# A change to a kernel

A Trainium2 kernel in raw Bass. Each change is traced through the code before it is run; then its result is given, and at the end why.

## The inputs

From the reference program:

~~~python
kernel_name = 'mk_adaln_ffn_d1_seqx_r4_6548fc'
_drawn_inputs = setup_inputs
def setup_inputs(seed: int=0):
    np.random.seed(seed)
    _w = jnp.asarray
    def _rec_inputs():
        import jax
        import jax.numpy as jnp
        _rk = jax.random.key(seed)
        x = -0.000125 + 0.9999 * jax.random.normal(jax.random.fold_in(_rk, 1), (2, 1024, 256), jnp.float32)
        _lenS = 1024 - jax.random.randint(jax.random.fold_in(_rk, 7), (2,), 0, max(1, 1024 // 4) + 1, jnp.int32)
        _lenS2 = 1024 - jax.random.randint(jax.random.fold_in(_rk, 8), (2,), 0, max(1, 1024 // 4) + 1, jnp.int32)
        cond_512 = 0.00782532 + 1.00527 * jax.random.normal(jax.random.fold_in(_rk, 11), (2, 128), jnp.float32)
        return (x, cond_512)
    x, cond_512 = _rec_inputs()
    def _L0_cond_setup():
        import jax, jax.numpy as jnp
        import numpy as np
        IN_DIM = 256
        OUT_DIM = 256
        MU_DIM = 128
        K = 30
        key = jax.random.key(seed)
        k1, k2, k3, k4, k5 = jax.random.split(key, 5)
        B, S = (16, 512)
        x = jax.random.normal(k1, (B, S, IN_DIM), dtype=jnp.float32)
        mu = jax.random.normal(k2, (B, MU_DIM), dtype=jnp.float32)
        W_dec = jax.random.normal(k3, (MU_DIM, (IN_DIM + 1) * K), dtype=jnp.float32) / np.sqrt(MU_DIM)
        b_dec = jax.random.normal(k4, ((IN_DIM + 1) * K,), dtype=jnp.float32) * 0.01
        V = jax.random.normal(k5, (K, OUT_DIM), dtype=jnp.float32) / np.sqrt(K)
        return {'x': x, 'mu': mu, 'W_dec': W_dec, 'b_dec': b_dec, 'V': V}
    _L0_cond_all = _L0_cond_setup()
    _L0_cond_in = {k: v for k, v in _L0_cond_all.items() if k in ('W_dec', 'b_dec', 'V')}
    del _L0_cond_all
    def _L0_ffn_setup():
        import jax, jax.numpy as jnp
        import numpy as np
        E = 8
        K = 2
        D = 256
        H = 256
        B, T = (2, 256)
        key = jax.random.key(seed)
        ks = jax.random.split(key, 6)
        s = 0.02
        return {'x': jax.random.normal(ks[0], (B, T, D), dtype=jnp.float32), 'gate_w': jax.random.normal(ks[1], (E, D), dtype=jnp.float32) * s, 'lb_bias': jnp.zeros((E,), dtype=jnp.float32), 'w1': jax.random.normal(ks[2], (E, H, D), dtype=jnp.float32) * s, 'w2': jax.random.normal(ks[3], (E, D, H), dtype=jnp.float32) * s, 'cfc': jax.random.normal(ks[4], (H, D), dtype=jnp.float32) * s, 'cproj': jax.random.normal(ks[5], (D, H), dtype=jnp.float32) * s}
    _L0_ffn_all = _L0_ffn_setup()
    _L0_ffn_in = {k: v for k, v in _L0_ffn_all.items() if k in ('gate_w', 'lb_bias', 'w1', 'w2', 'cfc', 'cproj')}
    del _L0_ffn_all
    return {'x': x, 'cond_512': cond_512, 'L0_cond_W_dec': _L0_cond_in['W_dec'], 'L0_cond_b_dec': _L0_cond_in['b_dec'], 'L0_cond_V': _L0_cond_in['V'], 'L0_ffn_gate_w': _L0_ffn_in['gate_w'], 'L0_ffn_lb_bias': _L0_ffn_in['lb_bias'], 'L0_ffn_w1': _L0_ffn_in['w1'], 'L0_ffn_w2': _L0_ffn_in['w2'], 'L0_ffn_cfc': _L0_ffn_in['cfc'], 'L0_ffn_cproj': _L0_ffn_in['cproj']}
def setup_inputs(seed=0):
    import zlib
    import numpy as np
    out = dict(_drawn_inputs(seed))
    spreads = {'L0_ffn_lb_bias': (0.0, 0.294)}
    factors = {'L0_cond_b_dec': 2.934}
    for name, (base, spread) in spreads.items():
        noise = np.random.default_rng([zlib.crc32(name.encode()), seed]).standard_normal(out[name].shape)
        drawn = base * np.exp(spread * noise) if base else spread * noise
        out[name] = jnp.asarray(drawn.astype(out[name].dtype))
    for name, factor in factors.items():
        out[name] = (out[name] * factor).astype(out[name].dtype)
    return out
~~~

## The kernel

This version passes the check below. Parts that the changes do not touch are left out, as marked.

~~~python
from contextlib import ExitStack
import concourse.bass as bass
from concourse import mybir
F32 = mybir.dt.float32
F32R = mybir.dt.float32r
F16 = mybir.dt.float16
I32 = mybir.dt.int32
ALU = mybir.AluOpType
ACT = mybir.ActivationFunctionType
X_AXIS = mybir.AxisListType.X
P = 128
BATCH, SEQ, D = 2, 1024, 256
N = BATCH * SEQ
E, H = 8, 256
MU, RANK = 128, 30
KD = D // P
CH = 512
NC = N // CH
CT = CH // P
G = 2
GN = N // G
GJ = GN // P
GC = NC // G
GT = (2 * GN + E * (P - 1)) // P
NT = G * GT
NQ = NT // 2
RING = 3
WCH = 6
WK = RANK // WCH
STAGE = 4
EW = KD * H + KD * D
BIG = 3.0e38
_WIDTHS = [("mu", BATCH), ("b_main", KD * RANK), ("gate", KD * E), ("lb", E), ("rank_score", E),
# ... lines 34 to 38 left out
PACK = _at
F16_TRI, F16_ONES, F16_IOTA, F16_TILE, F16_PACK = 0, P, 2 * P, 3 * P, 3 * P + GT + GT % 2
def build_moe(nc, small, small16, wdec, xT, xrows, experts, out):
    rows_dram = [nc.dram_tensor(f"cond_rows{g}", (GN, D), F32, kind="Internal").ap() for g in range(G)]
    y_dram = [nc.dram_tensor(f"expert_rows{g}", ((GT + 1) * P, D), F32, kind="Internal").ap() for g in range(G)]
# ... lines 44 to 46 left out
    with ExitStack() as ctx:
        def sb(name, shape, dt=F32):
            return ctx.enter_context(nc.sbuf_tensor(name, shape, dt))
        def sem(name):
            return ctx.enter_context(nc.semaphore(name))
# ... lines 52 to 82 left out
        slot = sb("slot", [P, 2, GJ])
# ... lines 84 to 101 left out
        at += RING * 2 * D
        y_sb = wreg[:, at:at + RING * 2 * D].rearrange("p (r t d) -> p r t d", r=RING, t=2)
        fin_xo = xo[:, :, :, :].rearrange("p c k n -> p (c k n)")
        fin_at = N // P * D
        fin_fit = (RANK * (D + 1) - fin_at) // (2 * D)
        def fin(g, j, c):
            if g == 0:
                return fin_xo[:, (2 * j + c) * D:(2 * j + c + 1) * D]
            if j < fin_fit:
                return wreg[:, fin_at + (2 * j + c) * D:fin_at + (2 * j + c + 1) * D]
            return orow[:, j - fin_fit, c, :]
        def col(name, rows=P):
            return pack[0:rows, COL[name][0]:COL[name][1]]
        tri = pack16[:, F16_TRI:F16_TRI + P]
        ones = pack16[:, F16_ONES:F16_ONES + P]
# ... lines 117 to 119 left out
        bank = [ctx.enter_context(nc.psum_tensor(f"bank{i}", [P, 512], F32)) for i in range(8)]
        route_ps = bank[0:2]
        pair_ps = bank[2:4]
        cond_ps = bank[4:8]
        x_ps, z_ps, ht_ps, y_ps = bank[4:8]
        out_ps = bank[6:8]
        small_loaded = sem("small_loaded")
# ... lines 127 to 131 left out
        gathered = [sem(f"gathered{r}") for r in range(RING)]
        y_written = [sem(f"y_written{r}") for r in range(RING)]
        edge_written = sem("edge_written")
        fin_loaded = [sem(f"fin_loaded{j}") for j in range(GJ)]
# ... lines 136 to 146 left out
        xt_done = sem("xt_done")
        z_done = sem("z_done")
        htr_done = sem("htr_done")
        yps_done = sem("yps_done")
        x_hi = sem("x_hi")
        gate_hi = sem("gate_hi")
# ... lines 153 to 160 left out
        ht_hi = sem("ht_hi")
        y_copied = sem("y_copied")
        sigmoid_done = sem("sigmoid_done")
        x_lo = sem("x_lo")
        gate_lo = sem("gate_lo")
        u_ready = sem("u_ready")
        cw_lo = sem("cw_lo")
        bias_ready = sem("bias_ready")
        o_ready = sem("o_ready")
        o_lo = sem("o_lo")
        route_step = sem("route_step")
        lg_ready = sem("lg_ready")
        mask_ready = sem("mask_ready")
        onehot_ready = sem("onehot_ready")
        token_ready = sem("token_ready")
        squared = sem("squared")
        sh_lo = sem("sh_lo")
        xs_lo = sem("xs_lo")
        ht_lo = sem("ht_lo")
        acc_ready = sem("acc_ready")
        half_ready = sem("half_ready")
        out_ready = sem("out_ready")
        x_lo_pool = sem("x_lo_pool")
        w_lo = sem("w_lo")
        DVE_X = 2
        GAP = 2
        LAST = NQ - 1
        LOOPS = (NQ - 2 - 3) // RING
        PEELED = range(2 + RING * LOOPS, NQ)
        BOUNDARY = (GT - 1) // 2
        assert GT % 2 == 1 and 0 < LOOPS and NT % 2 == 0 and GJ * 2 * 256 == NC * KD * CH
        block = ctx.enter_context(nc.Block())
        @block.sync
        def _(sp):
            sp.dma_start(pack[:, :], small).then_inc(small_loaded, 16)
            sp.dma_start(pack16[:, :], small16).then_inc(small_loaded, 16)
            width = WK * (D + 1)
            for i in range(WCH):
                if i == WCH - 1:
                    sp.dma_start(xo[:, 0, :, :], xT[0]).then_inc(x_loaded[0], 16)
                sp.dma_start(wreg[:, i * width:(i + 1) * width],
                             wdec[:, i * width:(i + 1) * width]).then_inc(wdec_loaded[i], 16)
            for c in range(1, NC):
                sp.dma_start(xo[:, c, :, :], xT[c]).then_inc(x_loaded[c], 16)
            sp.wait_ge(decoded, 1)
            for n in range(E + 1):
                if n >= STAGE:
                    sp.wait_ge(w_hi, n - STAGE + 1)
                    sp.wait_ge(w_lo, n - STAGE + 1)
                e = (n + E) % (E + 1)
                sp.dma_start(stage[:, n % STAGE, :], experts[e]).then_inc(stage_loaded[n % STAGE], 16)
            sp.wait_ge(w_hi, E + 1)
            sp.wait_ge(w_lo, E + 1)
            sp.dma_start(acc, xrows_v).then_inc(xrows_loaded, 16)
            def write_y(g, q, r, n, written=None):
                sp.wait_ge(y_copied, n)
                sp.dma_start(y_v[g][bass.ds(q - g * BOUNDARY, 1)].rearrange("a p t d -> p (a t) d"),
                             y_sb[:, r, :, :]).then_inc(y_written[r] if written is None else written, 16)
            def write_all(g, first, end):
                loops = (end - first) // RING
                with sp.Fori(0, loops) as i:
                    for u in range(RING):
                        write_y(g, RING * i + (first + u), (first + u) % RING, RING * i + (first + u + 1))
                for q in range(first + RING * loops, end):
                    write_y(g, q, q % RING, q + 1)
            write_all(0, 0, BOUNDARY)
            write_y(1, BOUNDARY, BOUNDARY % RING, BOUNDARY + 1, edge_written)
            sp.wait_ge(edge_written, 16)
            write_y(0, BOUNDARY, BOUNDARY % RING, BOUNDARY + 1)
            write_all(1, BOUNDARY + 1, NQ)
            for g in range(G):
                for j in range(GJ):
                    sp.wait_ge(out_ready, g * GJ + j + 1)
                    t0 = (g * GJ + j) * P
                    sp.dma_start(out[t0:t0 + P, :], fin(g, j, 1)).then_inc(out_written, 16)
            sp.wait_ge(out_written, 16 * G * GJ)
        @block.gpsimd
        def _(pool):
            for c in range(DVE_X, NC):
                pool.wait_ge(x_hi, c + 1)
                nc.gpsimd.tensor_tensor(xo_lo[:, c, :, :], xo[:, c, :, :], xo_hi[:, c, :, :].bitcast(F32),
                                        ALU.subtract).then_inc(x_lo_pool, 1)
            for n in range(E + 1):
                e = (n + E) % (E + 1)
                pool.wait_ge(w_hi, n + 1)
                nc.gpsimd.tensor_tensor(w_hl[:, e, 1, :], stage[:, n % STAGE, :], w_hl[:, e, 0, :].bitcast(F32),
                                        ALU.subtract).then_inc(w_lo, 1)
            def writes(r, pairs):
                return 16 * len(range(r, pairs, RING))
            def gather_y(g, j):
                for c in range(2):
                    nc.gpsimd.indirect_dma_start(
                        out=fin(g, j, c), out_offset=None, in_=y_dram[g],
                        in_offset=bass.IndirectOffsetOnAxis(ap=slot_i[:, g, c, j:j + 1], axis=0),
                    ).then_inc(fin_loaded[j], 16)
            pending = [(0, j) for j in range(GJ)]
            for q in range(NQ):
                for t in range(2):
                    s = 2 * q + t
                    g = s // GT
                    if s % GT == 0:
                        pool.wait_ge(token_ready, g + 1)
                        for r in range(2):
                            pool.wait_ge(rows_written[g][r], 16 * (GJ // 4))
                    if t == 0 and q >= RING:
                        pool.wait_ge(xt_done, q - RING + 1)
                    nc.gpsimd.indirect_dma_start(
                        out=xs[:, q % RING, t, :], out_offset=None, in_=rows_dram[g],
                        in_offset=bass.IndirectOffsetOnAxis(ap=token_of[:, s:s + 1], axis=0),
                    ).then_inc(gathered[q % RING], 16)
                if q >= BOUNDARY + 6 and pending:
                    if pending[0] == (0, 0):
                        for r in range(RING):
                            pool.wait_ge(y_written[r], writes(r, BOUNDARY + 1))
                        pool.wait_ge(token_done, G)
                        pool.wait_ge(rows_done, G * GJ // 2)
                        pool.wait_ge(o_lo, NC)
                    for _ in range(2):
                        if pending:
                            gather_y(*pending.pop(0))
            while pending:
                gather_y(*pending.pop(0))
            for r in range(RING):
                pool.wait_ge(y_written[r], writes(r, NQ))
            for j in range(GJ):
                gather_y(1, j)
        @block.tensor
        def _(pe):
            mm = nc.tensor.matmul
            def split_product(dst, terms):
                last = None
                for n, ((s_hi, s_lo), (m_hi, m_lo)) in enumerate(terms):
                    mm(dst, s_hi, m_hi, start=(n == 0), stop=False)
                    mm(dst, s_hi, m_lo, start=False, stop=False)
                    last = mm(dst, s_lo, m_hi, start=False, stop=(n == len(terms) - 1))
                return last
            pe.wait_ge(small_loaded, 32)
            u_ps = route_ps[0][:, 0:KD * RANK * BATCH].rearrange("p (h k b) -> p h k b", h=KD, b=BATCH)
# ... lines 299 to 358 left out
            def rows(g):
                for n in range(g * GJ // 2, (g + 1) * GJ // 2):
                    if n < 2:
                        pe.wait_ge(cw_lo, n + 1)
                    else:
                        pe.wait_ge(rows_copied, n - 1)
                    for t in range(2):
                        c, tt = (2 * n + t) // CT, (2 * n + t) % CT
                        for k in range(KD):
                            last = nc.tensor.transpose(pair_ps[n % 2][:, t * D + k * P:t * D + (k + 1) * P],
                                                       xo[:, c, k, tt * P:(tt + 1) * P], ident)
                    last.then_inc(rows_done, 1)
            def counts(g):
                pe.wait_ge(mask_ready, g + 1)
                cnt = route_ps[g][:, 0:GJ * E]
                flat = mask16[:, g, :, :].rearrange("p j e -> p (j e)")
                mm(cnt, tri, flat, start=True, stop=False)
                for j in range(GJ - 1):
                    later = GJ - 1 - j
                    mm(route_ps[g][:, (j + 1) * E:GJ * E].rearrange("p (j e) -> p j e", e=E), ones,
                       mask16[:, g, j:j + 1, :].to_broadcast([P, later, E]),
                       start=False, stop=(j == GJ - 2))
                mm(route_ps[g][:, GJ * E:(GJ + 1) * E], ones, msum16[:, g, :],
                   start=True, stop=True).then_inc(counts_done, 1)
            def tokens(g):
                for n in range(2 * GJ):
                    pe.wait_ge(onehot_ready, g * (2 * GJ + 1) + n + 2)
                    last = mm(route_ps[g][:, 0:GT], oh_lane[:, n, :], oh_token[:, n, :],
                              start=(n == 0), stop=(n == 2 * GJ - 1))
                last.then_inc(token_done, 1)
            def w_part(e, part, layer, k, m=None):
                lo = layer * KD * H + k * D
                return w_hl[:, e, part, lo:lo + D] if m is None else w_hl[:, e, part, lo + m * P:lo + (m + 1) * P]
            def shared_first(c):
                if c == 0:
                    pe.wait_ge(w_hi, 1)
                    pe.wait_ge(w_lo, 1)
                pe.wait_ge(o_lo, c + 1)
                for m in range(KD):
                    n = KD * c + m
                    if n < 2:
                        pe.wait_ge(rows_copied, G * GJ // 2)
                    else:
                        pe.wait_ge(squared, (n - 1) if n < KD * GAP + 2 else (n - 1) + NQ)
                    terms = [((w_part(E, 0, 0, k, m), w_part(E, 1, 0, k, m)),
                              (xo_hi[:, c, k, :], xo_lo[:, c, k, :])) for k in range(KD)]
                    split_product(pair_ps[n % 2][:, :], terms).then_inc(sh1_done, 1)
            def shared_second(c):
                pe.wait_ge(sh_hi, KD * (c + 1))
                pe.wait_ge(sh_lo, KD * (c + 1))
                for v in range(2):
                    n = 2 * c + v
                    if n < 2:
                        pe.wait_ge(o_ready, KD * NC)
                    elif n in (2 * GAP, 2 * GAP + 1):
                        pe.wait_ge(ht_lo, NQ)
                        pe.wait_ge(y_copied, NQ)
                    else:
                        pe.wait_ge(acc_ready, n - 1)
                    for t in range(2):
                        at_ = (2 * v + t) * P
                        terms = [((sh_hl[:, 0, k, at_:at_ + P], sh_hl[:, 1, k, at_:at_ + P]),
                                  (w_part(E, 0, 1, k), w_part(E, 1, 1, k))) for k in range(KD)]
                        last = split_product(out_ps[n % 2][:, t * D:(t + 1) * D], terms)
                    last.then_inc(sh2_done, 1)
# ... lines 424 to 432 left out
            shared_first(0)
            tokens(0)
            shared_second(0)
            counts(1)
            shared_first(1)
            tokens(1)
            shared_second(1)
            def expert_of(s):
                return pe.value_load(owner[0:1, bass.ds(s, 1)], min_val=0, max_val=E - 1)
            def dyn_w(e, part, layer, k):
                lo = layer * KD * H + k * D
                return w_hl[:, bass.ds(e, 1), part, lo:lo + D]
            def transpose_x(r, n_gathered):
                pe.wait_ge(gathered[r], 32 * n_gathered)
                for t in range(2):
                    for k in range(KD):
                        last = nc.tensor.transpose(x_ps[:, (t * KD + k) * P:(t * KD + k + 1) * P],
                                                   xs[:, r, t, k * P:(k + 1) * P], ident)
                last.then_inc(xt_done, 1)
            def first_layer(experts_, q):
                pe.wait_ge(xs_lo, q + 1)
                pe.wait_ge(squared, KD * GAP + q)
                for t in range(2):
                    terms = [((xs_hl[:, 0, t, k, :], xs_hl[:, 1, t, k, :]),
                              (dyn_w(experts_[t], 0, 0, k), dyn_w(experts_[t], 1, 0, k))) for k in range(KD)]
                    last = split_product(z_ps[:, t * H:(t + 1) * H], terms)
                last.then_inc(z_done, 1)
            def second_layer(experts_, q, y_free):
                pe.wait_ge(ht_lo, q + 1)
                if y_free is not None:
                    pe.wait_ge(y_copied, y_free)
                for t in range(2):
                    terms = [((ht_hl[:, 0, t, k, :], ht_hl[:, 1, t, k, :]),
                              (dyn_w(experts_[t], 0, 1, k), dyn_w(experts_[t], 1, 1, k))) for k in range(KD)]
                    last = split_product(y_ps[:, t * D:(t + 1) * D], terms)
                last.then_inc(yps_done, 1)
            def transpose_h(q):
                pe.wait_ge(squared, KD * GAP + q + 1)
                for t in range(2):
                    for k in range(KD):
                        last = nc.tensor.transpose(ht_ps[:, (t * KD + k) * P:(t * KD + k + 1) * P],
                                                   hid[:, t * H + k * P:t * H + (k + 1) * P], ident)
                last.then_inc(htr_done, 1)
            pe.wait_ge(w_lo, E + 1)
            pe.wait_ge(o_ready, KD * NC)
            pe.wait_ge(acc_ready, 2 * GAP)
            transpose_x(0, 1)
            for q in (0, 1):
                first_layer([expert_of(2 * q + t) for t in range(2)], q)
                transpose_x((q + 1) % RING, 1)
                if q == 1:
                    second_layer([expert_of(t) for t in range(2)], 0, None)
                transpose_h(q)
            with pe.Fori(0, LOOPS) as i:
                for u in range(RING):
                    q = RING * i + (2 + u)
                    now = [expert_of(2 * RING * i + (4 + 2 * u + t)) for t in range(2)]
                    before = [expert_of(2 * RING * i + (2 + 2 * u + t)) for t in range(2)]
                    first_layer(now, q)
                    transpose_x((u + 3) % RING, i + ((3 + u) // RING + 1))
                    second_layer(before, RING * i + (1 + u), RING * i + (1 + u))
                    transpose_h(q)
            for q in PEELED:
                first_layer([expert_of(2 * q + t) for t in range(2)], q)
                if q < LAST:
                    transpose_x((q + 1) % RING, (q + 1) // RING + 1)
                second_layer([expert_of(2 * q - 2 + t) for t in range(2)], q - 1, q - 1)
                transpose_h(q)
            second_layer([expert_of(2 * LAST + t) for t in range(2)], LAST, LAST)
            for c in range(GAP, NC):
                shared_first(c)
                shared_second(c)
        @block.scalar
        def _(act):
            copy = nc.scalar.activation
            def split_x(c):
                act.wait_ge(x_loaded[c], 16)
                copy(xo_hi[:, c, :, :], xo[:, c, :, :], ACT.Copy).then_inc(x_hi, 1)
            def split_w(n):
                e = (n + E) % (E + 1)
                act.wait_ge(stage_loaded[n % STAGE], 16 * (n // STAGE + 1))
                copy(w_hl[:, e, 0, :], stage[:, n % STAGE, :], ACT.Copy).then_inc(w_hi, 1)
            def split_o(c):
                act.wait_ge(o_ready, KD * (c + 1))
                copy(xo_hi[:, c, :, :], xo[:, c, :, :], ACT.Copy).then_inc(o_hi, 1)
            def copy_rows(n):
                g = 2 * n // GJ
                act.wait_ge(rows_done, n + 1)
                if n >= 2:
                    act.wait_ge(rows_written[2 * (n - 2) // GJ][n % 2], 16 * ((n - 2) % (GJ // 2) // 2 + 1))
                copy(orow[:, n % 2, :, :], pair_ps[n % 2][:, :].rearrange("p (t d) -> p t d", d=D),
                     ACT.Copy).then_inc(rows_copied, 1)
                act.wait_ge(rows_copied, n + 1)
                act.dma_start(rows_v[g][n % (GJ // 2)], orow[:, n % 2, :, :]).then_inc(rows_written[g][n % 2], 16)
            def relu_unit(ps, produced, n_produced, n_squared):
                act.wait_ge(produced, n_produced)
                if n_squared is not None:
                    act.wait_ge(squared, n_squared)
                copy(relu[:, :], ps[:, :], ACT.Relu).then_inc(relu_done, 1)
            def split_shared(c, m, n):
                act.wait_ge(squared, n + 1)
                if c >= 1:
                    act.wait_ge(sh2_done, 2 * c)
                copy(sh_hl[:, 0, m, :], hid[:, :], ACT.Copy).then_inc(sh_hi, 1)
            act.wait_ge(small_loaded, 32)
            copy(gate_hl[:, :, :, 0], col("gate").rearrange("p (k e) -> p k e", e=E), ACT.Copy).then_inc(gate_hi, 1)
            split_x(0)
            act.wait_ge(ut_done, 1)
            copy(ut_sb[:, :], route_ps[1][0:RANK, 0:BATCH * D], ACT.Copy).then_inc(ut_copied, 1)
            for b in range(BATCH):
                act.wait_ge(param_done, b + 2)
                copy(cw_hl[:, b, 0, :], pair_ps[b][:, :], ACT.Copy).then_inc(cw_hi, 1)
            for c in range(1, NC):
                split_x(c)
# ... lines 547 to 549 left out
                for _ in range(1):
                    split_w(w_n)
                    w_n += 1
            split_o(GC)
            for n in range(GJ // 2):
                copy_rows(n)
            for c in range(GC + 1, NC):
                split_w(w_n)
                w_n += 1
                split_o(c)
            for n in range(GJ // 2, GJ):
                copy_rows(n)
            act.wait_ge(lg_ready, 1)
            copy(gate_s[:, 0, :], lg[:, 0, :, :].rearrange("p j e -> p (j e)"), ACT.Sigmoid).then_inc(sigmoid_done, 1)
            for c in range(GAP):
                for m in range(KD):
                    n = KD * c + m
                    relu_unit(pair_ps[n % 2], sh1_done, n + 1, n if n else None)
                    split_shared(c, m, n)
                    if w_n <= E:
                        split_w(w_n)
                        w_n += 1
            while w_n <= E:
                split_w(w_n)
                w_n += 1
            act.wait_ge(lg_ready, 2)
            copy(gate_s[:, 1, :], lg[:, 1, :, :].rearrange("p j e -> p (j e)"), ACT.Sigmoid).then_inc(sigmoid_done, 1)
            def split_xs(q, n_first):
                act.wait_ge(xt_done, q + 1)
                if n_first is not None:
                    act.wait_ge(z_done, n_first)
                copy(xs_hl[:, 0, :, :, :].rearrange("p t k n -> p (t k n)"), x_ps[:, :], ACT.Copy).then_inc(xs_hi, 1)
            def split_ht(q, n_second):
                act.wait_ge(htr_done, q + 1)
                if n_second is not None:
                    act.wait_ge(yps_done, n_second)
                copy(ht_hl[:, 0, :, :, :].rearrange("p t k n -> p (t k n)"), ht_ps[:, :], ACT.Copy).then_inc(ht_hi, 1)
            def copy_y(q, r, n_written):
                act.wait_ge(yps_done, q + 1)
                if n_written is not None:
                    act.wait_ge(y_written[r], 16 * n_written)
                copy(y_sb[:, r, :, :].rearrange("p t d -> p (t d)"), y_ps[:, :], ACT.Copy).then_inc(y_copied, 1)
            UNITS = KD * GAP
            split_xs(0, None)
            for q in (0, 1):
                relu_unit(z_ps, z_done, q + 1, UNITS + q)
                split_xs(q + 1, q + 1)
                if q == 1:
                    copy_y(0, 0, None)
                split_ht(q, q if q else None)
            with act.Fori(0, LOOPS) as i:
                for u in range(RING):
                    q = RING * i + (2 + u)
                    relu_unit(z_ps, z_done, RING * i + (3 + u), RING * i + (UNITS + 2 + u))
                    split_xs(RING * i + (3 + u), RING * i + (3 + u))
                    copy_y(RING * i + (1 + u), (1 + u) % RING, i + (1 + u) // RING if u == 2 else i)
                    split_ht(q, RING * i + (2 + u))
            for q in PEELED:
                relu_unit(z_ps, z_done, q + 1, UNITS + q)
                if q < LAST:
                    split_xs(q + 1, q + 1)
                copy_y(q - 1, (q - 1) % RING, (q - 1) // RING)
                split_ht(q, q)
            copy_y(LAST, LAST % RING, LAST // RING)
            for c in range(GAP, NC):
                for m in range(KD):
                    n = KD * c + m
                    relu_unit(pair_ps[n % 2], sh1_done, n + 1, n + NQ)
                    split_shared(c, m, n + NQ)
        @block.vector
        def _(dve):
            tt, ts, stt, red = (nc.vector.tensor_tensor, nc.vector.tensor_scalar,
                                nc.vector.scalar_tensor_tensor, nc.vector.tensor_reduce)
            steps = [0]
            def step(ins):
                ins.then_inc(route_step, 1)
                steps[0] += 1
                dve.wait_ge(route_step, steps[0])
            def split_x(c):
                dve.wait_ge(x_hi, c + 1)
                tt(xo_lo[:, c, :, :], xo[:, c, :, :], xo_hi[:, c, :, :].bitcast(F32), ALU.subtract).then_inc(x_lo, 1)
            def add_bias(c):
                b = c * CH // SEQ
                for m in range(KD):
                    dve.wait_ge(cond_done, KD * c + KD)
                    ts(xo[:, c, m, :], cond_ps[(KD * c + m) % 4][:, :], bias[:, m, b:b + 1], None,
                       ALU.add).then_inc(o_ready, 1)
            def split_o(c):
                dve.wait_ge(o_hi, c + 1)
                tt(xo_lo[:, c, :, :], xo[:, c, :, :], xo_hi[:, c, :, :].bitcast(F32), ALU.subtract).then_inc(o_lo, 1)
            def choose(g):
                dve.wait_ge(logits_done, g + 1)
                red(lg[:, g, :, :], route_ps[g][:, 0:GJ * 2 * E].rearrange("p (j e s) -> p j e s", e=E, s=2),
                    X_AXIS, ALU.add).then_inc(lg_ready, 1)
                dve.wait_ge(lg_ready, g + 1)
                step(tt(biased[:, 0, :, :], lg[:, g, :, :],
                        col("lb").unsqueeze(1).to_broadcast([P, GJ, E]), ALU.add))
# ... lines 647 to 658 left out
                step(tt(mask16[:, g, :, :], sel[:, g, 0, :, :], sel[:, g, 1, :, :], ALU.add))
                with nc.allow_low_precision(reason="sums of at most 8 ones are exact in float16"):
                    red(msum16[:, g, :], mask16[:, g, :, :].rearrange("p j e -> p e j"), X_AXIS,
                        ALU.add).then_inc(mask_ready, 1)
            def place(g):
                dve.wait_ge(counts_done, g + 1)
                step(ts(ntile_i[:, :], route_ps[g][:, GJ * E:(GJ + 1) * E], 1.0 / P,
                        (P - 1) / P - (P - 1) / (2 * P), ALU.mult, ALU.add))
# ... lines 667 to 673 left out
                step(tt(picked[:, :, :, :].rearrange("p c j e -> p c (j e)"),
                        sel[:, g, :, :, :].rearrange("p c j e -> p c (j e)"),
                        slot_e[:, :, :].rearrange("p j e -> p (j e)").unsqueeze(1).to_broadcast([P, 2, GJ * E]),
                        ALU.mult))
                step(red(slot[:, :, :], picked[:, :, :, :], X_AXIS, ALU.add))
                step(ts(tile_i[:, :, :], slot[:, :, :], 1.0 / P, -(P - 1) / (2 * P), ALU.mult, ALU.add))
                step(nc.vector.tensor_copy(tile_f[:, :, :], tile_i[:, :, :]))
                step(stt(lane_f[:, :, :], tile_f[:, :, :], -float(P), slot[:, :, :], ALU.mult, ALU.add))
                if g:
                    dve.wait_ge(token_done, g)
                step(tt(oh_tile[:, :, :], iota_tile.unsqueeze(1).to_broadcast([P, 2 * GJ, GT]),
                        tile_f[:, :, :].rearrange("p c j -> p (c j)").unsqueeze(2).to_broadcast([P, 2 * GJ, GT]),
# ... lines 686 to 690 left out
                for n in range(2 * GJ):
                    ts(oh_lane[:, n, :], iota_lane, lane_f[:, n // GJ, n % GJ:n % GJ + 1], None,
                       ALU.is_equal).then_inc(onehot_ready, 1)
                step(tt(owner_cmp[:, :, :],
                        pack[0:1, COL["tile_no"][0]:COL["tile_no"][1]].unsqueeze(2).to_broadcast([1, GT, E]),
                        scan[0:1, 3, 4:].unsqueeze(1).to_broadcast([1, GT, E]), ALU.is_ge))
                step(red(owner_f[:, :], owner_cmp[:, :, :], X_AXIS, ALU.add))
                step(ts(owner[:, g * GT:(g + 1) * GT], owner_f[:, :], float(E - 1), None, ALU.min))
                step(ts(slot_i[:, g, :, :], slot[:, :, :], float(g * P), None, ALU.add))
                dve.wait_ge(token_done, g + 1)
                nc.vector.tensor_copy(token_of[:, g * GT:(g + 1) * GT], route_ps[g][:, 0:GT]).then_inc(token_ready, 1)
            def weights(g):
                dve.wait_ge(sigmoid_done, g + 1)
                step(tt(picked[:, :, :, :].rearrange("p c j e -> p c (j e)"),
                        sel[:, g, :, :, :].rearrange("p c j e -> p c (j e)"),
                        gate_s[:, g, :].unsqueeze(1).to_broadcast([P, 2, GJ * E]), ALU.mult))
                step(red(wgt[:, g, :, :], picked[:, :, :, :], X_AXIS, ALU.add))
                step(tt(wsum[:, :], wgt[:, g, 0, :], wgt[:, g, 1, :], ALU.add))
                step(ts(wsum[:, :], wsum[:, :], 1e-6, None, ALU.add))
                step(nc.vector.reciprocal(wsum[:, :], wsum[:, :]))
                step(tt(wgt[:, g, :, :], wgt[:, g, :, :], wsum[:, :].unsqueeze(1).to_broadcast([P, 2, GJ]), ALU.mult))
            def square(ps, n, n_free, free):
                dve.wait_ge(relu_done, n + 1)
                if free is not None:
                    dve.wait_ge(free, n_free)
                stt(hid[:, :], ps[:, :], 0.0, relu[:, :], ALU.max, ALU.mult).then_inc(squared, 1)
            def shared_unit(c, m, n, n_free, free):
                square(pair_ps[(KD * c + m) % 2], n, n_free, free)
                dve.wait_ge(sh_hi, KD * c + m + 1)
                tt(sh_hl[:, 1, m, :], hid[:, :], sh_hl[:, 0, m, :].bitcast(F32), ALU.subtract).then_inc(sh_lo, 1)
            def add_shared(n):
                dve.wait_ge(xrows_loaded, 16)
                dve.wait_ge(sh2_done, n + 1)
                tt(acc[:, 2 * n:2 * n + 2, :], out_ps[n % 2][:, :].rearrange("p (t d) -> p t d", d=D),
                   acc[:, 2 * n:2 * n + 2, :], ALU.add).then_inc(acc_ready, 1)
            dve.wait_ge(small_loaded, 32)
            dve.wait_ge(gate_hi, 1)
            tt(gate_hl[:, :, :, 1], col("gate").rearrange("p (k e) -> p k e", e=E),
               gate_hl[:, :, :, 0].bitcast(F32), ALU.subtract).then_inc(gate_lo, 1)
            step(nc.vector.memset(scan[:, :, :], 0.0))
            split_x(0)
            dve.wait_ge(decoded, 1)
            tt(u_sb[:, :, :, :].rearrange("p b h k -> p b (h k)"),
               route_ps[0][:, 0:KD * RANK * BATCH].rearrange("p (hk b) -> p b hk", b=BATCH),
               col("b_main").unsqueeze(1).to_broadcast([P, BATCH, KD * RANK]), ALU.add).then_inc(u_ready, 1)
            ts(u_last[:, :], route_ps[1][0:RANK, 0:BATCH], col("b_last", RANK), None, ALU.add).then_inc(u_ready, 1)
            dve.wait_ge(param_done, 1)
            nc.vector.tensor_copy(bias[:, :, :], cond_ps[0][:, 0:KD * BATCH].rearrange("p (m b) -> p m b", b=BATCH))\
                .then_inc(bias_ready, 1)
            for b in range(BATCH):
                dve.wait_ge(cw_hi, b + 1)
                tt(cw_hl[:, b, 1, :], pair_ps[b][:, :], cw_hl[:, b, 0, :].bitcast(F32), ALU.subtract)\
                    .then_inc(cw_lo, 1)
            for c in range(1, DVE_X):
                split_x(c)
            dve.wait_ge(bias_ready, 1)
            for c in range(GC + 1):
                add_bias(c)
                split_o(c)
            choose(0)
            for c in range(GC + 1, NC):
                add_bias(c)
                split_o(c)
            place(0)
            weights(0)
            choose(1)
            UNITS = KD * GAP
            for c in range(GAP):
                for m in range(KD):
                    n = KD * c + m
                    shared_unit(c, m, n, n, sh_lo if n else None)
            place(1)
            weights(1)
            for n in range(2 * GAP):
                add_shared(n)
            def split_xs(q):
                dve.wait_ge(xs_hi, q)
                tt(xs_hl[:, 1, :, :, :].rearrange("p t k n -> p (t k n)"), x_ps[:, :],
                   xs_hl[:, 0, :, :, :].rearrange("p t k n -> p (t k n)").bitcast(F32), ALU.subtract)\
                    .then_inc(xs_lo, 1)
            def split_ht(q):
                dve.wait_ge(ht_hi, q)
                tt(ht_hl[:, 1, :, :, :].rearrange("p t k n -> p (t k n)"), ht_ps[:, :],
                   ht_hl[:, 0, :, :, :].rearrange("p t k n -> p (t k n)").bitcast(F32), ALU.subtract)\
                    .then_inc(ht_lo, 1)
            split_xs(1)
            for q in (0, 1):
                square(z_ps, UNITS + q, q if q else UNITS, htr_done if q else sh_lo)
                split_xs(q + 2)
                split_ht(q + 1)
            with dve.Fori(0, LOOPS) as i:
                for u in range(RING):
                    square(z_ps, RING * i + (UNITS + 2 + u), RING * i + (2 + u), htr_done)
                    split_xs(RING * i + (4 + u))
                    split_ht(RING * i + (3 + u))
            for q in PEELED:
                square(z_ps, UNITS + q, q, htr_done)
                if q < LAST:
                    split_xs(q + 2)
                split_ht(q + 1)
            def combine(g, j):
                dve.wait_ge(fin_loaded[j], 32 * (g + 1))
                stt(fin(g, j, 0), fin(g, j, 0), wgt[:, g, 0, j:j + 1], acc[:, g * GJ + j, :],
                    ALU.mult, ALU.add).then_inc(half_ready, 1)
                dve.wait_ge(half_ready, g * GJ + j + 1)
                stt(fin(g, j, 1), fin(g, j, 1), wgt[:, g, 1, j:j + 1], fin(g, j, 0),
                    ALU.mult, ALU.add).then_inc(out_ready, 1)
            done = 0
            for c in range(GAP, NC):
                for m in range(KD):
                    n = KD * c + m
                    shared_unit(c, m, n + NQ, NQ if n == UNITS else n, htr_done if n == UNITS else sh_lo)
                    for _ in range(GJ // (KD * (NC - GAP))):
                        combine(0, done)
                        done += 1
                add_shared(2 * c)
                add_shared(2 * c + 1)
            for j in range(GJ):
                if j % 2 == 0:
                    dve.wait_ge(acc_ready, GJ // 2 + j // 2 + 1)
                combine(1, j)
def kernel(x, cond_512, L0_cond_W_dec, L0_cond_b_dec, L0_cond_V, L0_ffn_gate_w, L0_ffn_lb_bias,
           L0_ffn_w1, L0_ffn_w2, L0_ffn_cfc, L0_ffn_cproj):
    import numpy as np
    import concourse.bacc as bacc
    from concourse.bass_utils import run_bass_kernel_spmd
    def arr(a):
        return np.asarray(a)
    rows = arr(x).reshape(N, D)
    x_t = np.ascontiguousarray(rows.T.reshape(KD, P, NC, CH).transpose(2, 1, 0, 3))
# ... lines 821 to 823 left out
    def put(name, a):
        small[0:a.shape[0], COL[name][0]:COL[name][1]] = a
# ... lines 826 to 829 left out
    put("lb", np.tile(arr(L0_ffn_lb_bias), (P, 1)))
    put("V", arr(L0_cond_V))
    put("rank_score", np.tile(np.arange(E, 0, -1, dtype=np.float32), (P, 1)))
    put("token", (np.arange(GJ)[None, :] * P + np.arange(P)[:, None]).astype(np.float32))
    put("tile_no", np.tile(np.arange(GT, dtype=np.float32), (P, 1)))
    put("ident", np.eye(P, dtype=np.float32))
# ... lines 836 to 840 left out
    def halves(w):
        return w.T.reshape(KD, P, -1).transpose(1, 0, 2).reshape(P, -1)
    first = [arr(L0_ffn_w1)[e] for e in range(E)] + [arr(L0_ffn_cfc)]
    second = [arr(L0_ffn_w2)[e] for e in range(E)] + [arr(L0_ffn_cproj)]
# ... lines 845 to 848 left out
    args = [nc.dram_tensor(k, a.shape, mybir.dt.from_np(a.dtype), kind="ExternalInput").ap()
            for k, a in arrays.items()]
    out = nc.dram_tensor("out_dram", (N, D), F32, kind="ExternalOutput").ap()
    build_moe(nc, *args, out)
    r = run_bass_kernel_spmd(nc, [arrays], core_ids=[0])
    return r.results[0]["out_dram"].reshape(BATCH, SEQ, D)
~~~

## The check

Each version is built for the chip and then run in the instruction-level simulator with its race detector on. The run must end, and the outputs must be finite and agree with the reference within bounds. A version can fail by a data race, a semaphore race, a deadlock, NaN or inf, wrong values, a read of memory that it has not written, or a refusal by the build. The simulator fills memory that was never written with NaN and refuses most reads of bytes that still belong to an earlier tile.

## Change 1, to the kernel above

~~~diff
--- before.py
+++ after.py
@@ -185,10 +185,23 @@
         DVE_X = 2
         GAP = 2
         LAST = NQ - 1
-        LOOPS = (NQ - 2 - 3) // RING
-        PEELED = range(2 + RING * LOOPS, NQ)
+        HEAD = 2 + RING
+        LOOPS = (NQ - HEAD - 1) // RING
+        TAIL = range(HEAD + RING * LOOPS, NQ)
         BOUNDARY = (GT - 1) // 2
         assert GT % 2 == 1 and 0 < LOOPS and NT % 2 == 0 and GJ * 2 * 256 == NC * KD * CH
+        def for_pairs(engine, body):
+            for q in range(HEAD):
+                body(q, q % RING, q // RING)
+            with engine.Fori(0, LOOPS) as i:
+                for q0 in range(HEAD, HEAD + RING):
+                    body(RING * i + q0, q0 % RING, i + q0 // RING)
+            for q in TAIL:
+                body(q, q % RING, q // RING)
+        def is_first(q):
+            return isinstance(q, int) and q == 0
+        def is_last(q):
+            return isinstance(q, int) and q == LAST
         block = ctx.enter_context(nc.Block())
         @block.sync
         def _(sp):
@@ -457,10 +470,10 @@
                               (dyn_w(experts_[t], 0, 0, k), dyn_w(experts_[t], 1, 0, k))) for k in range(KD)]
                     last = split_product(z_ps[:, t * H:(t + 1) * H], terms)
                 last.then_inc(z_done, 1)
-            def second_layer(experts_, q, y_free):
+            def second_layer(experts_, q):
                 pe.wait_ge(ht_lo, q + 1)
-                if y_free is not None:
-                    pe.wait_ge(y_copied, y_free)
+                if not is_first(q):
+                    pe.wait_ge(y_copied, q)
                 for t in range(2):
                     terms = [((ht_hl[:, 0, t, k, :], ht_hl[:, 1, t, k, :]),
                               (dyn_w(experts_[t], 0, 1, k), dyn_w(experts_[t], 1, 1, k))) for k in range(KD)]
@@ -477,28 +490,15 @@
             pe.wait_ge(o_ready, KD * NC)
             pe.wait_ge(acc_ready, 2 * GAP)
             transpose_x(0, 1)
-            for q in (0, 1):
+            def tile_pair(q, slot, turn):
                 first_layer([expert_of(2 * q + t) for t in range(2)], q)
-                transpose_x((q + 1) % RING, 1)
-                if q == 1:
-                    second_layer([expert_of(t) for t in range(2)], 0, None)
+                if not is_last(q):
+                    transpose_x((slot + 1) % RING, turn + (slot + 1) // RING + 1)
+                if not is_first(q):
+                    second_layer([expert_of(2 * (q - 1) + t) for t in range(2)], q - 1)
                 transpose_h(q)
-            with pe.Fori(0, LOOPS) as i:
-                for u in range(RING):
-                    q = RING * i + (2 + u)
-                    now = [expert_of(2 * RING * i + (4 + 2 * u + t)) for t in range(2)]
-                    before = [expert_of(2 * RING * i + (2 + 2 * u + t)) for t in range(2)]
-                    first_layer(now, q)
-                    transpose_x((u + 3) % RING, i + ((3 + u) // RING + 1))
-                    second_layer(before, RING * i + (1 + u), RING * i + (1 + u))
-                    transpose_h(q)
-            for q in PEELED:
-                first_layer([expert_of(2 * q + t) for t in range(2)], q)
-                if q < LAST:
-                    transpose_x((q + 1) % RING, (q + 1) // RING + 1)
-                second_layer([expert_of(2 * q - 2 + t) for t in range(2)], q - 1, q - 1)
-                transpose_h(q)
-            second_layer([expert_of(2 * LAST + t) for t in range(2)], LAST, LAST)
+            for_pairs(pe, tile_pair)
+            second_layer([expert_of(2 * LAST + t) for t in range(2)], LAST)
             for c in range(GAP, NC):
                 shared_first(c)
                 shared_second(c)
@@ -574,42 +574,31 @@
                 w_n += 1
             act.wait_ge(lg_ready, 2)
             copy(gate_s[:, 1, :], lg[:, 1, :, :].rearrange("p j e -> p (j e)"), ACT.Sigmoid).then_inc(sigmoid_done, 1)
-            def split_xs(q, n_first):
+            def split_xs(q):
                 act.wait_ge(xt_done, q + 1)
-                if n_first is not None:
-                    act.wait_ge(z_done, n_first)
+                if not is_first(q):
+                    act.wait_ge(z_done, q)
                 copy(xs_hl[:, 0, :, :, :].rearrange("p t k n -> p (t k n)"), x_ps[:, :], ACT.Copy).then_inc(xs_hi, 1)
-            def split_ht(q, n_second):
+            def split_ht(q):
                 act.wait_ge(htr_done, q + 1)
-                if n_second is not None:
-                    act.wait_ge(yps_done, n_second)
+                if not is_first(q):
+                    act.wait_ge(yps_done, q)
                 copy(ht_hl[:, 0, :, :, :].rearrange("p t k n -> p (t k n)"), ht_ps[:, :], ACT.Copy).then_inc(ht_hi, 1)
-            def copy_y(q, r, n_written):
+            def copy_y(q, slot, turn):
                 act.wait_ge(yps_done, q + 1)
-                if n_written is not None:
-                    act.wait_ge(y_written[r], 16 * n_written)
-                copy(y_sb[:, r, :, :].rearrange("p t d -> p (t d)"), y_ps[:, :], ACT.Copy).then_inc(y_copied, 1)
+                if not isinstance(turn, int) or turn > 0:
+                    act.wait_ge(y_written[slot], 16 * turn)
+                copy(y_sb[:, slot, :, :].rearrange("p t d -> p (t d)"), y_ps[:, :], ACT.Copy).then_inc(y_copied, 1)
             UNITS = KD * GAP
-            split_xs(0, None)
-            for q in (0, 1):
-                relu_unit(z_ps, z_done, q + 1, UNITS + q)
-                split_xs(q + 1, q + 1)
-                if q == 1:
-                    copy_y(0, 0, None)
-                split_ht(q, q if q else None)
-            with act.Fori(0, LOOPS) as i:
-                for u in range(RING):
-                    q = RING * i + (2 + u)
-                    relu_unit(z_ps, z_done, RING * i + (3 + u), RING * i + (UNITS + 2 + u))
-                    split_xs(RING * i + (3 + u), RING * i + (3 + u))
-                    copy_y(RING * i + (1 + u), (1 + u) % RING, i + (1 + u) // RING if u == 2 else i)
-                    split_ht(q, RING * i + (2 + u))
-            for q in PEELED:
-                relu_unit(z_ps, z_done, q + 1, UNITS + q)
-                if q < LAST:
-                    split_xs(q + 1, q + 1)
-                copy_y(q - 1, (q - 1) % RING, (q - 1) // RING)
-                split_ht(q, q)
+            def tile_pair(q, slot, turn):
+                relu_unit(z_ps, z_done, q + 1, q + UNITS)
+                if not is_last(q):
+                    split_xs(q + 1)
+                if not is_first(q):
+                    copy_y(q - 1, (slot - 1) % RING, turn if slot else turn - 1)
+                split_ht(q)
+            split_xs(0)
+            for_pairs(act, tile_pair)
             copy_y(LAST, LAST % RING, LAST // RING)
             for c in range(GAP, NC):
                 for m in range(KD):
@@ -773,21 +762,16 @@
                 tt(ht_hl[:, 1, :, :, :].rearrange("p t k n -> p (t k n)"), ht_ps[:, :],
                    ht_hl[:, 0, :, :, :].rearrange("p t k n -> p (t k n)").bitcast(F32), ALU.subtract)\
                     .then_inc(ht_lo, 1)
-            split_xs(1)
-            for q in (0, 1):
-                square(z_ps, UNITS + q, q if q else UNITS, htr_done if q else sh_lo)
-                split_xs(q + 2)
-                split_ht(q + 1)
-            with dve.Fori(0, LOOPS) as i:
-                for u in range(RING):
-                    square(z_ps, RING * i + (UNITS + 2 + u), RING * i + (2 + u), htr_done)
-                    split_xs(RING * i + (4 + u))
-                    split_ht(RING * i + (3 + u))
-            for q in PEELED:
-                square(z_ps, UNITS + q, q, htr_done)
-                if q < LAST:
+            def tile_pair(q, slot, turn):
+                if is_first(q):
+                    square(z_ps, UNITS, UNITS, sh_lo)
+                else:
+                    square(z_ps, q + UNITS, q, htr_done)
+                if not is_last(q):
                     split_xs(q + 2)
                 split_ht(q + 1)
+            split_xs(1)
+            for_pairs(dve, tile_pair)
             def combine(g, j):
                 dve.wait_ge(fin_loaded[j], 32 * (g + 1))
                 stt(fin(g, j, 0), fin(g, j, 0), wgt[:, g, 0, j:j + 1], acc[:, g * GJ + j, :],
~~~

### Trace

**Step 1. The hunks in order.**
- Constants: `LOOPS` and the peeled range are rederived from `HEAD = 2 + RING`. `for_pairs`, `is_first` and `is_last` are added.
- PE `second_layer`: the `y_free` argument goes, and the wait on `y_copied` becomes `q` unless `q` is int 0.
- PE pair loop: one `tile_pair` replaces three copies. It touches banks `x_ps`, `z_ps`, `ht_ps`, `y_ps`, semaphores `gathered`, `xt_done`, `z_done`, `yps_done`, `htr_done`, and reads of `owner`.
- ACT: `split_xs`, `split_ht` and `copy_y` change signature. `tile_pair` touches `relu`, `xs_hl`, `ht_hl`, `y_sb` and `y_written`.
- DVE: one `tile_pair` covers `square`, `split_xs` and `split_ht`, touching `hid`, `xs_hl` and `ht_hl`.

**Step 2. Loop coverage.** N = 2048 and GN = 1024, so GJ = 8. GT = (2048 + 1016) // 128 = 23, NT = 46, NQ = 23, LAST = 22. Before: LOOPS = 18 // 3 = 6, covering q 2..19, with PEELED 20..22. After: HEAD = 5, LOOPS = (23 - 5 - 1) // 3 = 5, covering q 5..19, and TAIL = range(20, 23). The head covers 0..4. Every q from 0 to 22 occurs once, in order. `0 < LOOPS` holds. The printed SP and Pool code uses neither `LOOPS` nor `PEELED`: SP has its own `loops`, and Pool unrolls.

**Step 3. Slot and turn in the loop.** `body(RING * i + q0, q0 % RING, i + q0 // RING)` runs with q0 = 5, 6, 7.
- i = 0: (5, 2, 1), (6, 0, 2), (7, 1, 2).
- i = 2: (11, 2, 3), (12, 0, 4), (13, 1, 4).
- i = 4: (17, 2, 5), (18, 0, 6), (19, 1, 6).

In each triple the turn equals q // 3 and the slot equals q % 3. The tail gives (20, 2, 6), (21, 0, 7), (22, 1, 7), which continues correctly.

**Step 4. PE gather waits.** `transpose_x((slot + 1) % RING, turn + (slot + 1) // RING + 1)` should wait for pair q+1, which is use number (q+1)//3 + 1 of its ring entry.
- q = 0: entry 1, count 1. q = 1: entry 2, count 1. q = 2: entry 0, count 2, so 64 on `gathered[0]`, from pairs 0 and 3.
- q = 5: entry 0, count 1+1+1 = 3; pair 6 is the third on entry 0.
- q = 19: slot 1, turn 6, entry 2, count 7; pair 20 is the seventh on entry 2.
- q = 21: entry 1, count 8; pair 22 is the eighth.
- q = 22 skips, since `is_last(22)` is true.

The old loop gave q = 2 the call `transpose_x(3 % 3, 0 + (1 + 1))`, the same values. Pool's reuse wait `xt_done >= q - RING + 1` still sees one increment per pair, 23 in all.

**Step 5. PE second layer.** At q = 0 it is skipped. At q = 1 it is `second_layer(..., 0)`: `ht_lo >= 1` and no `y_copied` wait, as before with None. At q = 2 the argument is 1: `ht_lo >= 2`, `y_copied >= 1`. In the loop at q = 5 the argument is 4: `y_copied >= 4`. The old loop with i = 1, u = 0 waited for 3 + 1 = 4. The closing call waits `ht_lo >= 23` and `y_copied >= 22`, as before. Does `y_ps` stay guarded? Pair p writes it after copies 0..p-1 are counted, and DVE never reads it in these loops, so each overwrite is held back.

**Step 6. Expert indices.** `expert_of(2 * q + t)` at q = 5 gives 10, 11; old i = 1, u = 0: 6 + 4 + t = 10, 11. `2 * (q - 1) + t` gives 8, 9; old: 6 + 2 + t = 8, 9. The highest index in the loop is 39 and the highest overall is 45, inside `owner`'s written 2·GT = 46 columns. Inside `Fori`, q is a sum expression. Does an integer times such a sum build? The passing code already did it: `32 * n_gathered` with `i + (...)`, and `16 * n_written` with `i + 1`. Subtraction from a sum occurs in `q - g * BOUNDARY`. The forms used are therefore not new kinds of operand.

The second pair of `value_load`s now comes after the transposes. `owner` was complete before PE passed `acc_ready >= 2 * GAP`, because DVE issues `add_shared` after `place(1)`, whose `owner` write sits inside `step`, which waits for completion. The later load is ordered. Fewer values are live at once than with `now` and `before` together. The unrolled head adds loads, with short lives like those of the old peeled part.

**Step 7. ACT.** `relu_unit(z_ps, z_done, q + 1, q + UNITS)` with UNITS = 4: at q = 5, z_done 6, squared 9; old i = 1, u = 0: 3+3 = 6 and 3+6 = 9. `split_xs(q + 1)` waits xt_done q+2 and z_done q+1, equal to the old pair. `split_xs(0)` comes first without a z wait. `split_ht(q)` waits `yps_done >= q` for q > 0, as before.

Could the ring turn in `copy_y(q - 1, (slot - 1) % RING, turn if slot else turn - 1)` slip by one?
- q = 1: entry 0, turn 0, no wait.
- q = 2: entry 1, turn 0. q = 3: slot 0, entry 2, turn 1 - 1 = 0, no wait. The old waits here were for 0 and held nothing back.
- q = 4: entry 0, turn 1: `y_written[0] >= 16`, the store of pair 0.
- q = 5: entry 1, turn 1. q = 6: entry 2, turn 1. q = 7: entry 0, turn 2, for pair 6.
- q = 18: entry 2, turn 5, for pair 17. q = 22: entry 0, turn 7, for pair 21.

Each is (q-1)//3. In the loop `turn` is not an int, so the wait is always emitted. DMA completion is taken at full multiples of 16 per entry, which the Trainium skill (DMA: Bandwidth & Descriptors) requires. Pair 11 stores twice, first on `edge_written`, then 16 on `y_written[2]`. SP's second store is issued after the first is complete, so the entry's count of 64 (pairs 2, 5, 8, 11) covers both reads.

**Step 8. DVE.** q = 0: `square(z_ps, UNITS, UNITS, sh_lo)`, as before. q = 1: n = 5, htr_done 1. q = 5: n = 9, so relu_done 10 and htr_done 5; old i = 1, u = 0: n = 3+6 = 9 and 3+2 = 5. `split_xs(q + 2)` waits xs_hi q+2; at q = 21 it waits 23, the total. At q = 22 it is skipped, giving 1 + 22 = 23 increments of `xs_lo`. `split_ht(q + 1)` gives 23 of `ht_lo`. `tile_pair` on DVE ignores `slot`, and the parameter does not hide the SBUF tensor `slot` used in `place`, since it is local to the function.

**Step 9. Names and circular waits.** `UNITS` is bound before each `tile_pair`. `split_xs` and `split_ht` are defined before their calls. The order per engine is unchanged: PE first layer, transpose, second layer, transpose of hidden; ACT relu, xs, y, ht; DVE square, xs, ht. No new cross wait exists, so no new cycle arises. PSUM accesses keep the same semaphores, hence no new same-bank overlap.

**Step 10. Weighing.** No index, count or wait differs from the passing version, except zero-valued waits dropped. The omitted lines (among them parts of `choose`, `place`, `logits`, `cond`, `kernel`) are untouched by the diff. The riskiest item is ACT's overwrite of `y_sb` in the loop. It is closed by `act.wait_ge(y_written[slot], 16 * turn)` with turn = (q-1)//3. Builder handling of the doubled sum expression is a small residue. The forecast is a pass.

Verdict before the run: it passes the check (chance of passing: 95 in 100).

### Result

The version passed the check.

## Why change 1 passed

A near version deadlocked:

~~~text
DeadlockException: Deadlock detected!
simulate(): machine quiescent with 5 timeline(s) still parked — deadlock:
  Core 0: ACT waits for PE, PE waits for DVE, DVE waits for ACT.
  The program has branches, so an instruction said to be still to come may never run.
  Core 0: ACT is stuck at I-2690 (EventSemaphore, just before kernel.py:532): z_done (Sem147) is 17 and must be >= 21. PE I-1886 (Matmult, kernel.py:296) would add 1, but comes 20 instructions after I-1826, where PE is stuck; 2 more instructions would add to it.
[cut]
~~~

From that version to this one (the hunks that bear on the fault; one other is left out):

~~~diff
--- before.py
+++ after.py
@@ -191,4 +191,16 @@
         BOUNDARY = (GT - 1) // 2
         assert GT % 2 == 1 and 0 < LOOPS and NT % 2 == 0 and GJ * 2 * 256 == NC * KD * CH
+        def for_pairs(engine, body):
+            for q in range(HEAD):
+                body(q, q % RING, q // RING)
+            with engine.Fori(0, LOOPS) as i:
+                for q0 in range(HEAD, HEAD + RING):
+                    body(RING * i + q0, q0 % RING, i + q0 // RING)
+            for q in TAIL:
+                body(q, q % RING, q // RING)
+        def is_first(q):
+            return isinstance(q, int) and q == 0
+        def is_last(q):
+            return isinstance(q, int) and q == LAST
         block = ctx.enter_context(nc.Block())
         @block.sync
@@ -479,26 +491,13 @@
             pe.wait_ge(acc_ready, 2 * GAP)
             transpose_x(0, 1)
-            for q in (0, 1):
+            def tile_pair(q, slot, turn):
                 first_layer([expert_of(2 * q + t) for t in range(2)], q)
-                transpose_x((q + 1) % RING, 1)
-                if q == 1:
-                    second_layer([expert_of(t) for t in range(2)], 0, None)
+                if not is_last(q):
+                    transpose_x((slot + 1) % RING, turn + (slot + 1) // RING + 1)
+                if not is_first(q):
+                    second_layer([expert_of(2 * (q - 1) + t) for t in range(2)], q - 1)
                 transpose_h(q)
-            with pe.Fori(0, LOOPS) as i:
-                for u in range(RING):
-                    q = RING * i + (2 + u)
-                    now = [expert_of(2 * RING * i + (4 + 2 * u + t)) for t in range(2)]
-                    before = [expert_of(2 * RING * i + (2 + 2 * u + t)) for t in range(2)]
-                    first_layer(now, q)
-                    transpose_x((u + 3) % RING, i + ((3 + u) // RING + 1))
-                    second_layer(before, RING * i + (1 + u), RING * i + (1 + u))
-                    transpose_h(q)
-            for q in TAIL:
-                first_layer([expert_of(2 * q + t) for t in range(2)], q)
-                if q < LAST:
-                    transpose_x((q + 1) % RING, (q + 1) // RING + 1)
-                second_layer([expert_of(2 * q - 2 + t) for t in range(2)], q - 1, q - 1)
-                transpose_h(q)
-            second_layer([expert_of(2 * LAST + t) for t in range(2)], LAST, LAST)
+            for_pairs(pe, tile_pair)
+            second_layer([expert_of(2 * LAST + t) for t in range(2)], LAST)
             for c in range(GAP, NC):
                 shared_first(c)
@@ -576,40 +575,29 @@
             act.wait_ge(lg_ready, 2)
             copy(gate_s[:, 1, :], lg[:, 1, :, :].rearrange("p j e -> p (j e)"), ACT.Sigmoid).then_inc(sigmoid_done, 1)
-            def split_xs(q, n_first):
+            def split_xs(q):
                 act.wait_ge(xt_done, q + 1)
-                if n_first is not None:
-                    act.wait_ge(z_done, n_first)
+                if not is_first(q):
+                    act.wait_ge(z_done, q)
                 copy(xs_hl[:, 0, :, :, :].rearrange("p t k n -> p (t k n)"), x_ps[:, :], ACT.Copy).then_inc(xs_hi, 1)
-            def split_ht(q, n_second):
+            def split_ht(q):
                 act.wait_ge(htr_done, q + 1)
-                if n_second is not None:
-                    act.wait_ge(yps_done, n_second)
+                if not is_first(q):
+                    act.wait_ge(yps_done, q)
                 copy(ht_hl[:, 0, :, :, :].rearrange("p t k n -> p (t k n)"), ht_ps[:, :], ACT.Copy).then_inc(ht_hi, 1)
-            def copy_y(q, r, n_written):
+            def copy_y(q, slot, turn):
                 act.wait_ge(yps_done, q + 1)
-                if n_written is not None:
-                    act.wait_ge(y_written[r], 16 * n_written)
-                copy(y_sb[:, r, :, :].rearrange("p t d -> p (t d)"), y_ps[:, :], ACT.Copy).then_inc(y_copied, 1)
+                if not isinstance(turn, int) or turn > 0:
+                    act.wait_ge(y_written[slot], 16 * turn)
+                copy(y_sb[:, slot, :, :].rearrange("p t d -> p (t d)"), y_ps[:, :], ACT.Copy).then_inc(y_copied, 1)
             UNITS = KD * GAP
-            split_xs(0, None)
-            for q in (0, 1):
-                relu_unit(z_ps, z_done, q + 1, UNITS + q)
-                split_xs(q + 1, q + 1)
-                if q == 1:
-                    copy_y(0, 0, None)
-                split_ht(q, q if q else None)
-            with act.Fori(0, LOOPS) as i:
-                for u in range(RING):
-                    q = RING * i + (2 + u)
-                    relu_unit(z_ps, z_done, RING * i + (3 + u), RING * i + (UNITS + 2 + u))
-                    split_xs(RING * i + (3 + u), RING * i + (3 + u))
-                    copy_y(RING * i + (1 + u), (1 + u) % RING, i + (1 + u) // RING if u == 2 else i)
-                    split_ht(q, RING * i + (2 + u))
-            for q in TAIL:
-                relu_unit(z_ps, z_done, q + 1, UNITS + q)
-                if q < LAST:
-                    split_xs(q + 1, q + 1)
-                copy_y(q - 1, (q - 1) % RING, (q - 1) // RING)
-                split_ht(q, q)
+            def tile_pair(q, slot, turn):
+                relu_unit(z_ps, z_done, q + 1, q + UNITS)
+                if not is_last(q):
+                    split_xs(q + 1)
+                if not is_first(q):
+                    copy_y(q - 1, (slot - 1) % RING, turn if slot else turn - 1)
+                split_ht(q)
+            split_xs(0)
+            for_pairs(act, tile_pair)
             copy_y(LAST, LAST % RING, LAST // RING)
             for c in range(GAP, NC):
@@ -775,19 +763,14 @@
                    ht_hl[:, 0, :, :, :].rearrange("p t k n -> p (t k n)").bitcast(F32), ALU.subtract)\
                     .then_inc(ht_lo, 1)
-            split_xs(1)
-            for q in (0, 1):
-                square(z_ps, UNITS + q, q if q else UNITS, htr_done if q else sh_lo)
-                split_xs(q + 2)
-                split_ht(q + 1)
-            with dve.Fori(0, LOOPS) as i:
-                for u in range(RING):
-                    square(z_ps, RING * i + (UNITS + 2 + u), RING * i + (2 + u), htr_done)
-                    split_xs(RING * i + (4 + u))
-                    split_ht(RING * i + (3 + u))
-            for q in TAIL:
-                square(z_ps, UNITS + q, q, htr_done)
-                if q < LAST:
+            def tile_pair(q, slot, turn):
+                if is_first(q):
+                    square(z_ps, UNITS, UNITS, sh_lo)
+                else:
+                    square(z_ps, q + UNITS, q, htr_done)
+                if not is_last(q):
                     split_xs(q + 2)
                 split_ht(q + 1)
+            split_xs(1)
+            for_pairs(dve, tile_pair)
             def combine(g, j):
                 dve.wait_ge(fin_loaded[j], 32 * (g + 1))
~~~

The weak point is pair coverage. `HEAD = 2 + RING` gives `LOOPS` = (23 - 5 - 1) // 3 = 5 and `TAIL` = 20..22. That is complete only if the unrolled head covers 0..4. `for_pairs` ensures this with `for q in range(HEAD)` and `range(HEAD, HEAD + RING)`: 0..4, 5..19, 20..22 on PE, ACT and DVE alike.

The near version had the new constants but kept the old bodies: `for q in (0, 1)`, then a `Fori` of 5 trips based at 2, covering 2..16, then `for q in TAIL` from 20. Pairs 17, 18 and 19 were skipped on all three engines. PE had finished 17 first layers, which is the message's `z_done` of 17. At q = 20, ACT's `relu_unit(z_ps, z_done, q + 1, UNITS + q)` needs 21.

By count, PE likely stands at `xs_lo >= 21` in `first_layer`, where DVE has added only 1 + 17 = 18. DVE likely stands in `square` at `relu_done >= 25`, where ACT has added 4 + 17 = 21. That fits the printed cycle ACT, PE, DVE.

The deciding rule comes from the code: absolute wait targets computed from q are reachable only if every earlier pair issued its increments.

The trace in hindsight. The forecast was right. Step 2 decided it: it counted head, loop and tail as 0..4, 5..19 and 20..22, which is exactly what the near version gets wrong. Step 3 confirmed slot and turn on real trips. Step 6 argued the builder's handling of `2 * (q - 1)` from similar expressions in the passing code; the pass settles that it builds and gives the right experts in the simulator. The pass also supports step 7's ring turns for `y_written`. The partly omitted functions were untouched; step 6 leaned on one of them, `place`, but only on its printed `owner` line. A chip run is not run.

To carry over. When a peeled loop's start constant changes, list the iterations that prologue, loop and epilogue cover on every engine and check that they join without a gap, because waits computed from the absolute index need every earlier increment.
